# A change to a kernel

A Trainium2 kernel in raw Bass. Each change is traced through the code before it is run; then its result is given, and at the end why.

## The inputs

From the reference program:

~~~python
kernel_name = 'mk_conv_attn_hybrid_d2_conv_nchw256_r2_5fb6e2'
~~~

The reference program's inputs, by name, type and shape:

~~~text
x: float32 [8, 128, 32, 32]
L0_conv_bn_gamma: float32 [128]
L0_conv_bn_beta: float32 [128]
L0_conv_bn_mean: float32 [128]
L0_conv_bn_var: float32 [128]
L0_conv_dw_w: float32 [128]
L0_conv_pw_w: float32 [384, 128]
L0_conv_out_w: float32 [128, 128]
L0_conv_out_b: float32 [128]
L1_attn_w_qkv: float32 [384, 128]
L1_attn_w_proj: float32 [128, 128]
L1_attn_qn_w: float32 [2]
L1_attn_kn_w: float32 [2]
L1_ffn_Wr: float32 [128, 8]
L1_ffn_br: float32 [8]
L1_ffn_W1: float32 [8, 128, 128]
L1_ffn_b1: float32 [8, 128]
L1_ffn_g1: float32 [8, 128]
L1_ffn_be1: float32 [8, 128]
L1_ffn_m1: float32 [8, 128]
L1_ffn_v1: float32 [8, 128]
L1_ffn_W2: float32 [8, 128, 128]
L1_ffn_b2: float32 [8, 128]
L1_ffn_g2: float32 [8, 128]
L1_ffn_be2: float32 [8, 128]
L1_ffn_m2: float32 [8, 128]
L1_ffn_v2: float32 [8, 128]
L1_ffn_Wo: float32 [8, 128, 128]
L1_ffn_bo: float32 [8, 128]
~~~

## The kernel

This version passes the check below. Parts that the changes do not touch are left out, as marked.

~~~python
from contextlib import ExitStack
import concourse.bass as bass
from concourse import mybir
F32 = mybir.dt.float32
BF16 = mybir.dt.bfloat16
ACT = mybir.ActivationFunctionType
ALU = mybir.AluOpType
AX_X = mybir.AxisListType.X
ds = bass.ds
P = 128
B = 8
H = W = 32
T = H * W
HALF = T // 2
NT = T // P
NH0 = 4
D0 = P // NH0
NH1 = P // 2
NHB = B * NH1
NE = 8
HG = 4
NG = NHB // HG
BN_EPS0 = 1e-5
LN_EPS = 1e-5
RMS_EPS = 1e-6
BN_EPS = 1e-3
SCALE0 = D0 ** -0.5
SCALE1 = 2 ** -0.5
GUARD = 60.0
BIG = 3.0e38
INC = 16
QS = 256
STEPS = T // QS
SUB = 8
TURN = 2 * STEPS * SUB
GK = W
RB = P // GK
L_MOVE = NH0
L_EXP = 9
L_SUM = 10
L_NORM = 23
L_PV = 24
L_OUT = L_PV + SUB
TAIL = L_OUT
STACK = 12
QROWS, KROWS = STACK + 3, STACK
UNITS = [(j, t) for j in range(NT) for t in range(j, NT)]
UPC = 3
CHUNKS = [UNITS[i:i + UPC] for i in range(0, len(UNITS), UPC)]
NC = len(CHUNKS)
CW = UPC * HG * P
PRING = 6
VW = 44
def runs(chunk, split_half):
    out = []
    for i, (j, t) in enumerate(chunk):
        if out and out[-1][1] == j and out[-1][2] + out[-1][3] == t and not (
                split_half and t == NT // 2):
            out[-1][3] += 1
        else:
            out.append([i, j, t, 1])
    return out
CHUNK_A = max(c for c, ch in enumerate(CHUNKS) if any(t < NT // 2 for _, t in ch))
PARAMS = ["L1_ffn_b1", "L1_ffn_g1", "L1_ffn_be1", "L1_ffn_m1", "L1_ffn_v1",
          "L1_ffn_b2", "L1_ffn_g2", "L1_ffn_be2", "L1_ffn_m2", "L1_ffn_v2"]
VECTORS = ["L0_conv_bn_gamma", "L0_conv_bn_beta", "L0_conv_bn_mean", "L0_conv_bn_var",
           "L0_conv_dw_w", "L0_conv_out_b"]
NPR = NE * len(PARAMS) + len(VECTORS)
def hybrid_kernel(nc, a, out):
    x_v = a["x"].rearrange("b c h w -> c b (h w)")
    out_v = out.rearrange("b c h w -> c b (h w)")
    parts0 = nc.dram_tensor("parts0", (B, 6, P, T), BF16, kind="Internal").ap()
    values0 = nc.dram_tensor("values0", (B, P, T), F32, kind="Internal").ap()
    qstack = nc.dram_tensor("qstack", (QROWS, NHB, T), BF16, kind="Internal").ap()
    kstack = nc.dram_tensor("kstack", (KROWS, NHB, T), BF16, kind="Internal").ap()
    attn1 = nc.dram_tensor("attn1", (NHB, 3, T), F32, kind="Internal").ap()
    with ExitStack() as ctx:
        def sb(name, shape, dt=F32):
            return ctx.enter_context(nc.sbuf_tensor(name, shape, dt))
        def sem(name):
            return ctx.enter_context(nc.semaphore(name))
        X = sb("X", [P, B, T])
        WT = sb("WT", [P, 8 * P])
# ... lines 84 to 86 left out
        PT = sb("PT", [P, NPR])
        CV = sb("CV", [P, 64])
# ... lines 89 to 91 left out
        bo = sb("bo", [NE, P])
        eps_c = sb("eps_c", [P, 5])
        sel = sb("sel", [P, NE, P])
        Yall = sb("Yall", [P, B, T])
# ... lines 96 to 98 left out
            def __init__(self, at=0):
                self.at = at
# ... lines 101 to 117 left out
        cut = Cut()
        WR = cut([8, P])
        PRr = cut([P])
        cut = Cut(8 * 1024)
# ... lines 122 to 125 left out
        cut = Cut()
# ... lines 127 to 130 left out
        RS = [cut([NH0, QS], BF16) for _ in range(2)]
# ... lines 132 to 139 left out
        cut = Cut()
# ... lines 141 to 154 left out
        cut = Cut(in_c)
        Qs = [Yall[:, 2 + 2 * k:4 + 2 * k, :].rearrange("p b t -> p (b t)").bitcast(BF16)
              .rearrange("p (h t) -> p h t", h=HG) for k in range(2)]
        Ks = [Yall[:, 6:8, :].rearrange("p b t -> p (b t)").bitcast(BF16).rearrange("p (h t) -> p h t", h=HG),
              cut([HG, T], BF16)]
        Vg = [cut([NT, VW]) for _ in range(2)]
        PR1 = [cut([CW]) for _ in range(PRING)]
        Oe = [Yall[:, 0, :], Yall[:, 1, :]]
        cut = Cut()
        exc = [cut([T]) for _ in range(2)]
        esq = cut([T])
        edev = cut([NT])
        edev_t = cut([P])
        num = [[cut([T]) for _ in range(2)] for _ in range(2)]
        den = [cut([T]) for _ in range(2)]
        rden = [cut([T]) for _ in range(2)]
        expand = cut([2, P])
        xsum = cut([T])
        cut = Cut(cut.at)
        W1, W2, Wo = [cut([NE, P]) for _ in range(3)]
        wB = cut([NE, T])
        wT = cut([T])
        lg = cut([NT, NE])
        lw = cut([NT, NE])
        lm = cut([NT])
        h1 = [cut([HALF]) for _ in range(2)]
        h2 = [cut([HALF]) for _ in range(2)]
        h2w = [cut([HALF]) for _ in range(2)]
        res = [cut([HALF]) for _ in range(2)]
        ps = ctx.enter_context(nc.psum_tensor("ps", [P, 8 * HALF], F32))
        def bank(k, n=1):
            return ps[:, k * HALF:(k + n) * HALF]
        c_scale0, c_bias0, c_wq, c_ck, c_t = 0, 1, 2, 4, 6
        c_A1, c_B1, c_A2, c_B2, c_sd = 8, 16, 24, 32, 40
        def cv(c, n=1):
            return CV[:, c:c + n]
        def param(name):
            if name in PARAMS:
                k = NE * PARAMS.index(name)
                return PT[:, k:k + NE]
            k = NE * len(PARAMS) + VECTORS.index(name)
            return PT[:, k:k + 1]
        def wt(what):
            k, n = {"q0": (0, P), "k0": (P, P), "v0": (2 * P, P), "out": (3 * P, P),
                    "qk1": (4 * P, 2 * P), "v1": (6 * P, P), "proj": (7 * P, P)}[what]
            return WT[:, k:k + n]
        w_loaded, ffn_w_loaded = sem("w_loaded"), sem("ffn_w_loaded")
# ... lines 202 to 220 left out
        c_stored = [sem("c_stored_low"), sem("c_stored_high")]
        ones_set, c_kept = sem("ones_set"), sem("c_kept")
        e_pe, e_dve, e_act = [sem(n) for n in ("e_pe", "e_dve", "e_act")]
        e_pe_next, e_dve_next, e_den = sem("e_pe_next"), sem("e_dve_next"), sem("e_den")
        e_sum = sem("e_sum")
        e_loaded, e_set = [sem("e_loaded_even"), sem("e_loaded_odd")], sem("e_set")
        d_init, d_init_k = sem("d_first_slot_set"), sem("d_more_slots_set")
        d_vinit = sem("d_value_slots_set")
        d_loaded = [sem("d_loaded_even"), sem("d_loaded_odd")]
        d_qk, d_exp, d_mask, d_pv = [sem(n) for n in ("d_scores", "d_exp", "d_mask", "d_pv")]
        d_v, d_ev = sem("d_values"), sem("d_copied_out")
        d_stored = [sem("d_stored_even"), sem("d_stored_odd")]
        f_mm, f_dve, f_exp, f_set = [sem(n) for n in ("f_mm", "f_dve", "f_exp", "f_set")]
        f_wbps, f_wbA, f_wbV = sem("f_wb_product"), sem("f_wb_copied_act"), sem("f_wb_copied_dve")
        g_h1, g_r1, g_h2, g_r2 = [sem(n) for n in ("g_h1", "g_relu1", "g_h2", "g_relu2")]
        g_w, g_y3, g_y, g_res = [sem(n) for n in ("g_weighted", "g_third", "g_sum", "g_res")]
        out_stored = [sem("out_stored_low"), sem("out_stored_high")]
        W_LOADS = 4 + len(PARAMS) + len(VECTORS) + 3
        FFN_LOADS = 5
        K_LOADS, Q_LOADS = 6, 6
        RS_LOADS = 3 * NH0
        NSTEP = B * STEPS
        C_STORES = 13
        MASKS = [2 * sum(j == t for j, t in ch) for ch in CHUNKS]
        def wait(eng, s, v):
            if isinstance(v, int) and v <= 0:
                return
            eng.wait_ge(s, v)
        def peeled(eng, n, body):
            body(0)
            with eng.Fori(1, n) as i:
                body(i)
        def turns(eng, body):
            body(0, range(TURN))
            with eng.Fori(1, B // 2) as i:
                body(i, range(TURN))
            body(B // 2, range(TAIL + 1))
        def in_range(i, k, lag):
            if not isinstance(i, int):
                return True
            return 0 <= i * TURN + k - lag < B // 2 * TURN
        def wait_moved(eng, i, st):
            if isinstance(i, int) and i * 2 * STEPS + st < 0:
                return
            eng.wait_ge(rs_loaded[st % 2], i * (STEPS * RS_LOADS * INC) + (st // 2 + 1) * (RS_LOADS * INC))
        class Steps:
            def __init__(self, s, names):
                self.s, self.names = s, names
            def after(self, eng, i, name):
                wait(eng, self.s, i * len(self.names) + self.names.index(name) + 1)
        def turn_parts(i):
            return i < B // 2, i > 0
        def turns_c(eng, body):
            for i in range(B // 2 + 1):
                body(i)
        two = (0, 1)
        five = range(5)
        CN = Steps(c_pe_next, ["z", "mean"])
        CX = Steps(c_dve_next, ["x"])
        CP = Steps(c_pe, ["var", "turn", "wide", "val"])
        CD = Steps(c_dve, ["xc", "rec", "xn"])
        CA = Steps(c_act, ["sq", "sd", "turned", "cv"])
        RP = Steps(r_pe, ["q", "k"])
        RD = Steps(r_dve, ["rq", "rk", "n0", "n1", "n2", "n3", "rest0", "rest1", "rest2", "rest3", "guard", "rest4"])
        RA = Steps(r_act, [f"s{k}" for k in range(4)] + ["sd0", "sd1", "abs0", "abs1"]
                   + [f"{n}{k}" for n in ("hi", "mid") for k in range(4)] + ["hi4", "mid4"])
        RG = Steps(r_pool, ["ss0", "ss1", "p0", "p1", "bound", "own"] + [f"lo{k}" for k in five])
        EN = Steps(e_pe_next, ["den", "z", "mean"])
        EX = Steps(e_dve_next, ["y", "x"])
        EP = Steps(e_pe, ["var", "turn", "wide"])
        ED = Steps(e_dve, ["xc", "rec", "xn"])
        ES = Steps(e_sum, ["sum"])
        EA = Steps(e_act, ["sq", "sd", "turned"])
        def hi_plane(k):
            return 3 * k
        def half(ap, th):
            return ap[:, th * HALF:(th + 1) * HALF]
        def flat(ap):
            return ap.rearrange("p n t -> p (n t)")
        block = ctx.enter_context(nc.Block())
        @block.sync
        def _(sp):
# ... lines 303 to 317 left out
            sp.dma_start(X[:, 2:B, :], x_v[:, 2:B, :]).then_inc(x_loaded_rest, INC)
            sp.dma_start(Wr[:, :], a["L1_ffn_Wr"]).then_inc(ffn_w_loaded, INC)
            sp.dma_start(bo[:, :], a["L1_ffn_bo"]).then_inc(ffn_w_loaded, INC)
            def store_parts(i):
                for par in range(2):
                    b = i * 2 + par
                    sp.wait_ge(a_lo, b * 2 + 2)
                    sp.dma_start(parts0[ds(b, 1)].rearrange("o k p t -> p (o k) t"), parts[par])\
                        .then_inc(a_stored[par], INC)
                    sp.dma_start(values0[ds(b, 1)].rearrange("o p t -> p (o t)"), v_out[par])\
                        .then_inc(a_stored[par], INC)
            with sp.Fori(0, B // 2 - 1) as i:
                store_parts(i)
            def load_k(b, par):
                for tile, kinds in ((K1, (3, 4, 3)), (K2, (5, 3, 4))):
                    for r, kind in enumerate(kinds):
                        src = parts0[ds(b, 1), kind].rearrange("o (n i) t -> i (o n) t", n=NH0)
                        sp.dma_start(tile[par][D0 * r:D0 * (r + 1), :, :], src).then_inc(k_loaded[par], INC)
            def load_q(b, th):
                for tile, kinds in ((Q1, (0, 0, 1)), (Q2, (0, 2, 1))):
                    for r, kind in reversed(list(enumerate(kinds))):
                        src = parts0[ds(b, 1), kind, :, th * HALF:(th + 1) * HALF]\
                            .rearrange("o (n i) t -> i (o n) t", n=NH0)
                        sp.dma_start(tile[th][D0 * r:D0 * (r + 1), :, :], src).then_inc(q_loaded[th], INC)
            def load_v(b, par):
                sp.dma_start(V0[par], values0[ds(b, 1)].rearrange("o p t -> p (o t)")).then_inc(v_loaded[par], INC)
            def feed(i, last=False):
                for st in range(2 * STEPS):
                    g = i * (2 * STEPS) + st
# ... lines 347 to 377 left out
            def store_stacks(i, th):
                RG.after(sp, i * 2 + th, "lo4")
                pl = planes[th]
                def rows(dram, r, k):
                    return dram[r:r + k, ds(i * P, P), th * HALF:(th + 1) * HALF].rearrange("r h t -> h r t")
                for d in range(2):
                    q, k, r = hi_plane(d), hi_plane(2 + d), 6 * d
                    sp.dma_start(rows(qstack, r, 3), pl[:, q:q + 1, :].to_broadcast([P, 3, HALF]))\
                        .then_inc(c_stored[th], INC)
                    sp.dma_start(rows(qstack, r + 3, 2), pl[:, q + 1:q + 2, :].to_broadcast([P, 2, HALF]))\
                        .then_inc(c_stored[th], INC)
                    sp.dma_start(rows(qstack, r + 5, 1), pl[:, q + 2:q + 3, :]).then_inc(c_stored[th], INC)
                    sp.dma_start(rows(kstack, r, 3), pl[:, k:k + 3, :]).then_inc(c_stored[th], INC)
                    sp.dma_start(rows(kstack, r + 3, 2), pl[:, k:k + 2, :]).then_inc(c_stored[th], INC)
                    sp.dma_start(rows(kstack, r + 5, 1), pl[:, k:k + 1, :]).then_inc(c_stored[th], INC)
                g = hi_plane(4)
                sp.dma_start(rows(qstack, STACK, 3), pl[:, g:g + 3, :]).then_inc(c_stored[th], INC)
            with sp.Fori(0, B // 2 - 1) as i:
                for th in range(2):
                    store_stacks(i, th)
            store_stacks(B // 2 - 1, 0)
            def load_group(g, par):
                sp.dma_start(Qs[par][0:QROWS, :, :], qstack[:, ds(g * HG, HG), :]).then_inc(d_loaded[par], INC)
                sp.dma_start(Ks[par][0:KROWS, :, :], kstack[:, ds(g * HG, HG), :]).then_inc(d_loaded[par], INC)
            def store_group(g, par):
                sp.wait_ge(d_ev, g * 2 + 2)
                for j in range(HG):
                    sp.dma_start(attn1[ds(g * HG + j, 1)].rearrange("o r t -> (o r) t"),
                                 Oe[par][32 * j:32 * j + 3, :]).then_inc(d_stored[par], INC)
            for th in range(2):
                sp.wait_ge(c_stored[th], (B // 2 - 1) * C_STORES * INC)
            sp.wait_ge(d_init, 1)
            sp.wait_ge(d_init_k, 1)
# ... lines 411 to 414 left out
            for th in range(2):
                sp.wait_ge(c_stored[th], B // 2 * C_STORES * INC)
            with sp.Fori(0, NG // 2 - 1) as i:
                for par in range(2):
                    g = i * 2 + par
                    sp.wait_ge(d_qk, g * NC + NC)
                    load_group(g + 2, par)
                    store_group(g, par)
            for par in range(2):
                store_group(NG - 2 + par, par)
            for par in range(2):
                sp.wait_ge(d_stored[par], NG // 2 * HG * INC)
            sp.wait_ge(d_pv, NG * NC)
            def load_pair(i, slot):
                if i > 1:
                    EN.after(sp, 2 * i - 3, "z")
                for par in range(2):
                    for d in range(2):
                        sp.dma_start(num[slot][par][d:P:2, :], attn1[ds((i * 2 + par) * NH1, NH1), d, :])\
                            .then_inc(e_loaded[slot], INC)
                sp.dma_start(den[slot], attn1[ds(i * P, P), 2, :]).then_inc(e_loaded[slot], INC)
            for i in range(B // 2):
                load_pair(i, i % 2)
                if i == 1:
                    for w, name in ((W1, "L1_ffn_W1"), (W2, "L1_ffn_W2"), (Wo, "L1_ffn_Wo")):
                        sp.dma_start(w, a[name].rearrange("e d h -> d e h")).then_inc(ffn_w_loaded, INC)
            with sp.Fori(0, B) as i:
                for th in range(2):
                    sp.wait_ge(g_res, i * 2 + th + 1)
                    sp.dma_start(out_v[:, ds(i, 1), th * HALF:(th + 1) * HALF].rearrange("p o t -> p (o t)"),
                                 res[th]).then_inc(out_stored[th], INC)
            for th in range(2):
                sp.wait_ge(out_stored[th], B * INC)
        @block.gpsimd
        def _(pool):
# ... lines 450 to 456 left out
            pool.affine_select(out=ident[:, :], in_=ident[:, :], compare_op=ALU.not_equal, fill=1.0, base=0,
                               pattern=[[-1, P]], channel_multiplier=1).then_inc(ident_set, 1)
            pool.affine_select(out=causal[:, :], in_=causal[:, :], compare_op=ALU.is_ge, fill=0.0, base=0,
                               pattern=[[1, P]], channel_multiplier=-1).then_inc(ident_set, 1)
            pool.memset(sel[0:NE, :, :], 0.0).then_inc(f_set, 1)
            pool.wait_ge(f_set, 1)
            pool.affine_select(out=sel[0:NE, :, :], in_=sel[0:NE, :, :], compare_op=ALU.not_equal, fill=1.0,
                               base=0, pattern=[[-1, NE], [0, P]], channel_multiplier=1).then_inc(f_set, 1)
            pool.wait_ge(f_set, 2)
            pool.wait_ge(ident_set, 4)
            made = [0]
            def constant(ins):
                made[0] += 1
                ins.then_inc(b_const, 1)
                pool.wait_ge(b_const, made[0])
# ... lines 472 to 494 left out
            def pool_b(i):
                for par in range(2):
                    g = i * 2 + par
                    pool.wait_ge(b_rmid, g + 1)
                    if par:
                        pool.wait_ge(rs_loaded[0], i * (RS_LOADS * INC) + RS_LOADS * INC)
                    else:
                        wait(pool, rs_loaded[1], i * (RS_LOADS * INC))
                    pool.tensor_tensor(rec_parts[:, 2, :], rec_rest, rec_parts[:, 1, :], ALU.subtract).then_inc(b_rlo, 1)
# ... lines 504 to 506 left out
            def pool_c(i):
                for par in range(2):
# ... lines 509 to 511 left out
                    if back:
                        for k in range(2):
                            RA.after(pool, m, f"s{2 * k + 1}")
                            pool.tensor_tensor(ss[k], ss[k], sqa[k], ALU.add).then_inc(r_pool, 1)
                        RD.after(pool, m, "n3")
                        pool.tensor_tensor(tmp[2], q0, k0, ALU.mult).then_inc(r_pool, 1)
                        pool.tensor_tensor(tmp[3], q1, k1, ALU.mult).then_inc(r_pool, 1)
                        RA.after(pool, m, "abs1")
                        pool.tensor_tensor(tmp[0], tmp[0], tmp[1], ALU.add).then_inc(r_pool, 1)
                        RG.after(pool, m, "p1")
                        pool.tensor_tensor(tmp[2], tmp[2], tmp[3], ALU.add).then_inc(r_pool, 1)
                    if back:
                        for k in range(5):
                            RA.after(pool, m, f"mid{k}")
                            r = hi_plane(k)
                            pool.tensor_tensor(planes[par][:, r + 2, :], rst[k], planes[par][:, r + 1, :],
                                               ALU.subtract).then_inc(r_pool, 1)
                    if n == B - 1:
                        CN.after(pool, B - 1, "z")
                        pool.memset(Qs[0], 0.0).then_inc(d_init, 1)
            turns_c(pool, pool_c)
            pool.wait_ge(d_vinit, 2)
            CA.after(pool, B - 1, "cv")
            def group_values(g, par):
                pool.tensor_copy(Vg[par][:, :, 0:3 * HG], V1[:, :, ds(g * (3 * HG), 3 * HG)]).then_inc(d_v, 1)
            def pool_d(i):
                for par in range(2):
                    g = i * 2 + par
                    wait(pool, d_pv, g * NC - NC)
                    group_values(g, par)
            peeled(pool, NG // 2, pool_d)
            pool.wait_ge(d_pv, NG * NC)
            pool.memset(expand, 0.0).then_inc(e_set, 1)
            pool.memset(xsum, 0.0).then_inc(e_set, 1)
            pool.wait_ge(e_set, 2)
            for par in range(2):
                e_v = expand[:, par, :].rearrange("p (h d) -> p h d", d=2)
                pool.affine_select(out=e_v, in_=e_v, compare_op=ALU.not_equal, fill=1.0, base=-NH1 * par,
                                   pattern=[[-1, NH1], [0, 2]], channel_multiplier=1).then_inc(e_set, 1)
        @block.scalar
        def _(act):
            act.wait_ge(w_turned, 1)
            w = bank(0, 2)
            act.activation(WT[:, 0:3 * P].rearrange("p (s n i) -> p n s i", s=3, n=NH0),
                           w[:, 0:3 * P].rearrange("p (n s i) -> p n s i", s=3, n=NH0), ACT.Copy).then_inc(w_copied, 1)
# ... lines 557 to 562 left out
            def act_a(i):
                for par in range(2):
                    b = i * 2 + par
                    wait(act, a_stored[par], i * (2 * INC))
                    for k in range(2):
                        act.wait_ge(a_mm, b * 3 + k + 1)
                        act.activation(parts[par][:, 3 * k, :], bank(2 * k, 2), ACT.Copy).then_inc(a_hi, 1)
                    act.wait_ge(a_mm, b * 3 + 3)
                    act.activation(v_out[par], bank(4, 2), ACT.Copy).then_inc(a_hi, 1)
                    for k in range(2):
                        act.wait_ge(a_rest, b * 2 + k + 1)
                        act.activation(parts[par][:, 3 * k + 1, :], rest0[k], ACT.Copy).then_inc(a_hi, 1)
# ... lines 575 to 579 left out
            def act_b(i, subs):
                for k in subs:
                    K = i * TURN + k
# ... lines 583 to 617 left out
            def act_c(i):
                for par in range(2):
# ... lines 620 to 651 left out
                    if back:
                        for k in range(2):
                            RD.after(act, m, f"n{k}")
                            act.activation(tmp[k], nrm[k], ACT.Abs, scale=cv(c_ck + k)).then_inc(r_act, 1)
                        wait(act, c_stored[par], (i - 1) * (C_STORES * INC))
                        for k in range(4):
                            RD.after(act, m, f"n{k}")
# ... lines 659 to 670 left out
            def act_d(i):
                for par in range(2):
                    for c in range(NC):
                        k = i * (2 * NC) + (par * NC + c)
                        s = (par * NC + c) % 2
                        act.wait_ge(d_qk, k + 1)
                        wait(act, d_pv, k - (PRING - 1))
                        act.activation(PR1[(par * NC + c) % PRING], bank(UPC * s, UPC), ACT.Exp).then_inc(d_exp, 1)
            peeled(act, NG // 2, act_d)
# ... lines 680 to 693 left out
                def relu2(k):
                    n, e = i * (2 * NE) + k, k % NE
                    act.wait_ge(g_h2, n + 1)
                    wait(act, g_w, n - 1)
                    act.activation(h2[k % 2], bank(2 + k % 2), ACT.Relu, bias=cv(c_B2 + e),
                                   scale=cv(c_A2 + e)).then_inc(g_r2, 1)
# ... lines 700 to 710 left out
        def _(pe):
# ... lines 712 to 736 left out
            def sums_of(i, k, K):
                if in_range(i, k, L_SUM):
                    c = (k - L_SUM) % TURN
                    kb, sl = c % SUB, c // SUB % 2
                    if kb == 0:
                        wait(pe, b_summed, i * (2 * STEPS) + (k - L_SUM) // SUB)
                    pe.wait_ge(b_exp, K * 2 + (2 - 2 * L_SUM))
                    for n in range(NH0):
                        mm = pe.matmul(bank(7)[GK * n:GK * (n + 1), 0:QS],
                                       window[:, GK - RB - RB * kb:2 * GK - RB - RB * kb], E0[sl][:, kb, n, :],
                                       start=kb == 0, stop=kb == SUB - 1, skip_group_check=True)
                    mm.then_inc(b_sum, 1)
            def pe_b(i, subs):
                for k in subs:
                    K = i * TURN + k
# ... lines 752 to 814 left out
            def image(ap, n, th):
                return ap[:, n, th * HALF:(th + 1) * HALF]
            def variance(squares, b, t_sem):
                for t in range(NT):
                    mm = pe.matmul(bank(b)[:, t:t + 1], squares[:, t * P:(t + 1) * P], mean_w[:, 0:1],
                                   start=True, stop=True)
                mm.then_inc(t_sem, 1)
            def widen(rows, b, t_sem):
                for t in range(NT):
                    mm = pe.matmul(bank(b, 2)[:, t * P:(t + 1) * P], sel[0:NT, t, :], rows[0:NT, :],
                                   start=True, stop=True)
                mm.then_inc(t_sem, 1)
            def project(n):
                CD.after(pe, n - 1, "xc")
                for th in range(2):
                    mm = pe.matmul(bank(th), wt("out"), image(Yall, n, th), start=True, stop=True)
                mm.then_inc(c_pe_next, 1)
            def mean_of(n):
                CX.after(pe, n, "x")
                for th in range(2):
                    mm = pe.matmul(bank(th), mean_w[:, :], image(X, n, th), start=True, stop=True)
                mm.then_inc(c_pe_next, 1)
            def queries_keys(m):
                RD.after(pe, m - 1, "n3")
                CD.after(pe, m // 2 * 2 + 1, "xn")
                pe.wait_ge(c_kept, m // 2 + 1)
                xns = [(half(xn[0], 0), xn_high)[m % 2], half(xn[1], m % 2)]
                for k in range(4):
                    for im in range(2):
                        mm = pe.matmul(bank(4 + k)[NH1 * im:NH1 * (im + 1), :],
                                       wt("qk1")[:, NH1 * k:NH1 * (k + 1)], xns[im], start=True, stop=True)
                    if k % 2:
                        mm.then_inc(r_pe, 1)
# ... lines 848 to 871 left out
            pe.wait_ge(b_out, NSTEP)
            pe.wait_ge(f_set, 2)
            project(0)
            mean_of(0)
            turns_c(pe, pe_c)
            RD.after(pe, B - 1, "n3")
            def scores1(i, par, c):
                if c == 0:
                    pe.wait_ge(d_loaded[par], i * (2 * INC) + 2 * INC)
                wait(pe, d_exp, i * (2 * NC) + (par * NC + c - 1))
                at = UPC * ((par * NC + c) % 2)
                for h in range(HG - 1):
# ... lines 884 to 891 left out
            def values1(i, par, c):
                g = i * 2 + par
                if MASKS[c]:
                    pe.wait_ge(d_mask, g * sum(MASKS) + sum(MASKS[:c + 1]))
                else:
                    pe.wait_ge(d_exp, g * NC + (c + 1))
                if c == 0:
                    pe.wait_ge(d_v, g + 1)
                    wait(pe, d_ev, g * 2 - 1)
                if c == 1:
                    wait(pe, d_ev, g * 2)
                pr = PR1[(par * NC + c) % PRING]
                for s, j, t, n in runs(CHUNKS[c], True):
                    high = t >= NT // 2
                    first = j == 0 and t in (0, NT // 2)
                    last = (j, t + n) in ((NT // 2 - 1, NT // 2), (NT - 1, NT))
                    o = bank(7 if high else 6)[:, (t - high * NT // 2) * P:(t + n - high * NT // 2) * P]
                    for h in range(HG):
                        if h < HG - 1:
                            rhs = pr[:, h * HALF + s * P:h * HALF + (s + n) * P]
                        else:
                            rhs = pr.rearrange("p (u c) -> p u c", u=UPC)[:, s:s + n, UPC * P:HG * P]
                        mm = pe.matmul(o[32 * h:32 * (h + 1), :], Vg[par][:, j, 3 * h:3 * h + 32], rhs,
                                       start=first, stop=last, skip_group_check=True)
                mm.then_inc(d_pv, 1)
            def pe_d(i, first=False, last=False):
                for k in range(2 * NC):
                    nk = k + 2
                    if nk < 2 * NC:
                        scores1(i, nk // NC, nk % NC)
                    elif not last:
                        scores1(i + 1, 0, nk - 2 * NC)
                    if k:
                        values1(i, (k - 1) // NC, (k - 1) % NC)
                    elif not first:
                        values1(i - 1, 1, NC - 1)
# ... lines 928 to 930 left out
            with pe.Fori(1, NG // 2 - 1) as i:
                pe_d(i)
            pe_d(NG // 2 - 1, last=True)
            values1(NG // 2 - 1, 1, NC - 1)
            pe.wait_ge(d_exp, NG * NC)
            pe.wait_ge(d_ev, 2 * NG)
            pe.wait_ge(e_set, 4)
            def divisors(n):
                par, slot = n % 2, n // 2 % 2
                pe.wait_ge(e_den, n // 2 + 1)
                EX.after(pe, n - 1, "y")
                for th in range(2):
                    mm = pe.matmul(bank(th), expand[:, par, :], half(rden[slot], th), start=True, stop=True)
                mm.then_inc(e_pe_next, 1)
            def attended(n):
                par, slot = n % 2, n // 2 % 2
                EX.after(pe, n, "y")
                EX.after(pe, n - 1, "x")
                for th in range(2):
                    mm = pe.matmul(bank(2 + th), wt("proj"), half(num[slot][par], th), start=True, stop=True)
                mm.then_inc(e_pe_next, 1)
            def attended_mean(n):
                EX.after(pe, n, "x")
                ED.after(pe, n - 1, "xc")
                for th in range(2):
                    mm = pe.matmul(bank(4 + th), mean_w[:, :], half(X[:, n, :], th), start=True, stop=True)
                mm.then_inc(e_pe_next, 1)
# ... lines 958 to 960 left out
            for n in range(B):
# ... lines 962 to 973 left out
                if n + 1 < B:
                    attended_mean(n + 1)
            pe.wait_ge(ffn_w_loaded, FFN_LOADS * INC)
            ES.after(pe, B - 1, "sum")
            for t in range(NT):
                mm = pe.matmul(bank(0)[:, t * NE:(t + 1) * NE], xsum[:, t * P:(t + 1) * P], Wr[:, :],
                               start=True, stop=True)
            mm.then_inc(f_mm, 1)
            pe.wait_ge(f_dve, 6)
            for t in range(NT):
                mm = pe.transpose(bank(2, 2)[0:NE, t * P:(t + 1) * P], lw[:, t, :], ident[:, :])
            mm.then_inc(f_mm, 1)
            pe.wait_ge(f_dve, 7)
            pe.wait_ge(f_set, 2)
            for e in range(NE):
                wait(pe, f_wbA if e % 2 == 0 else f_wbV, e // 2)
                for th in range(2):
                    mm = pe.matmul(bank(4 + 2 * (e % 2) + th), sel[0:NE, e, :], wT[0:NE, th * HALF:(th + 1) * HALF],
                                   start=True, stop=True)
                mm.then_inc(f_wbps, 1)
            pe.wait_ge(f_wbA, NE // 2)
            pe.wait_ge(f_wbV, NE // 2)
            def pe_f(i):
                def second(k):
                    n = i * (2 * NE) + k
                    pe.wait_ge(g_r1, n + 1)
                    wait(pe, g_r2, n - 1)
                    pe.matmul(bank(2 + k % 2), W2[:, k % NE, :], h1[k % 2], start=True, stop=True).then_inc(g_h2, 1)
                def third(k):
                    n, th, e = i * (2 * NE) + k, k // NE, k % NE
                    pe.wait_ge(g_w, n + 1)
                    if e == 0:
                        wait(pe, g_res, i * 2 + (th - 1))
                    pe.matmul(bank(4 + th), Wo[:, e, :], h2w[k % 2], start=e == 0, stop=False).then_inc(g_y3, 1)
                    if e == NE - 1:
                        pe.matmul(bank(4 + th), bo[:, :], wT[0:NE, th * HALF:(th + 1) * HALF],
                                  start=False, stop=True).then_inc(g_y, 1)
                for k in range(2 * NE):
                    n = i * (2 * NE) + k
                    wait(pe, g_r1, n - 1)
                    th = k // NE
                    pe.matmul(bank(k % 2), W1[:, k % NE, :],
                              Yall[:, ds(i, 1), th * HALF:(th + 1) * HALF].rearrange("p o t -> p (o t)"),
                              start=True, stop=True).then_inc(g_h1, 1)
                    if k >= 1:
                        second(k - 1)
                    if k >= 2:
                        third(k - 2)
                second(2 * NE - 1)
                third(2 * NE - 2)
                third(2 * NE - 1)
            peeled(pe, B, pe_f)
        @block.vector
        def _(dve):
            dve.wait_ge(w_turned, 2)
            dve.tensor_copy(PT[:, :], bank(2)[:, 0:NPR]).then_inc(param_step, 1)
            dve.wait_ge(param_step, 1)
            dve.tensor_scalar(cv(c_sd, NE), param("L1_ffn_v1"), BN_EPS, None, ALU.add).then_inc(param_step, 1)
            dve.tensor_scalar(cv(c_sd + NE, NE), param("L1_ffn_v2"), BN_EPS, None, ALU.add)
            dve.tensor_scalar(cv(c_sd + 2 * NE), param("L0_conv_bn_var"), BN_EPS0, None, ALU.add)\
                .then_inc(param_step, 1)
            step = [3]
            def chain(ins):
                step[0] += 1
                ins.then_inc(param_step, 1)
                dve.wait_ge(param_step, step[0])
# ... lines 1040 to 1056 left out
            def dve_a(i):
                for par in range(2):
                    b = i * 2 + par
                    wait(dve, a_mm, b * 3 - 3)
                    dve.tensor_scalar(xbn[par], X[:, ds(b, 1), :].rearrange("p o t -> p (o t)"), cv(c_scale0),
                                      cv(c_bias0), ALU.mult, ALU.add).then_inc(a_bn, 1)
                    for k in range(2):
                        dve.wait_ge(a_hi, b * 5 + (k + 1))
                        wait(dve, a_lo, b * 2 + (k - 1))
                        dve.tensor_tensor(rest0[k], bank(2 * k, 2), parts[par][:, 3 * k, :],
                                          ALU.subtract).then_inc(a_rest, 1)
# ... lines 1068 to 1072 left out
            def dve_b(i, subs):
                for k in subs:
                    K = i * TURN + k
# ... lines 1076 to 1098 left out
            def residual(n):
                CN.after(dve, n, "z")
                dve.scalar_tensor_tensor(X[:, n, :], bank(0, 2), param("L0_conv_out_b"), X[:, n, :],
                                         ALU.add, ALU.add).then_inc(c_dve_next, 1)
            def dve_c(i):
                for par in range(2):
# ... lines 1105 to 1139 left out
                    if back:
                        def rest(k):
                            RA.after(dve, m, f"hi{k}")
                            RG.after(dve, m - 1, f"lo{k}")
                            dve.tensor_tensor(rst[k], nrm[k], planes[par][:, hi_plane(k), :], ALU.subtract)\
                                .then_inc(r_dve, 1)
                        for k in range(4):
                            rest(k)
                        RG.after(dve, m, "own")
                        dve.scalar_tensor_tensor(guard, tmp[2], GUARD, tmp[0], ALU.add, ALU.min).then_inc(r_dve, 1)
                        rest(4)
            residual(0)
# ... lines 1152 to 1157 left out
            def copy_out(i, par, hh):
                g = i * 2 + par
                if hh == 0:
                    wait(dve, d_stored[par], i * (HG * INC))
                    dve.wait_ge(d_pv, g * NC + (CHUNK_A + 1))
                else:
                    dve.wait_ge(d_pv, g * NC + NC)
                dve.tensor_copy(half(Oe[par], hh), bank(6 + hh)).then_inc(d_ev, 1)
            def dve_d(i):
                for par in range(2):
                    for c in range(NC):
                        if MASKS[c]:
                            dve.wait_ge(d_exp, i * (2 * NC) + (par * NC + c + 1))
                            pr = PR1[(par * NC + c) % PRING]
                            for s, (j, t) in enumerate(CHUNKS[c]):
# ... lines 1173 to 1184 left out
                            copy_out(i, par, 0)
            peeled(dve, NG // 2, dve_d)
            copy_out(NG // 2 - 1, 1, 1)
            def summed(n):
                ED.after(dve, n, "xn")
                ES.after(dve, n - 1, "sum")
                dve.tensor_tensor(xsum, xsum, Yall[:, n, :], ALU.add).then_inc(e_sum, 1)
            def reciprocal_of(i):
                dve.wait_ge(e_loaded[i % 2], (i // 2 + 1) * 5 * INC)
                EN.after(dve, 2 * i - 3, "den")
                dve.reciprocal(rden[i % 2], den[i % 2]).then_inc(e_den, 1)
            def added(n):
                y = num[n // 2 % 2][n % 2]
                EN.after(dve, n, "den")
                dve.tensor_tensor(y, y, bank(0, 2), ALU.mult).then_inc(e_dve_next, 1)
                if n % 2 == 1 and n + 1 < B:
                    reciprocal_of(n // 2 + 1)
            def joined(n):
                EN.after(dve, n, "z")
                dve.tensor_tensor(X[:, n, :], X[:, n, :], bank(2, 2), ALU.add).then_inc(e_dve_next, 1)
            dve.wait_ge(e_set, 2)
            reciprocal_of(0)
            added(0)
            joined(0)
            for n in range(B):
                EN.after(dve, n, "mean")
                ED.after(dve, n - 2, "xn")
                dve.tensor_tensor(exc[n % 2], X[:, n, :], bank(4, 2), ALU.subtract).then_inc(e_dve, 1)
                if n + 1 < B:
                    added(n + 1)
                EA.after(dve, n, "sd")
                dve.reciprocal(edev, edev).then_inc(e_dve, 1)
                if n + 1 < B:
                    joined(n + 1)
                EP.after(dve, n, "wide")
                dve.tensor_tensor(Yall[:, n, :], exc[n % 2], bank(6, 2), ALU.mult).then_inc(e_dve, 1)
                if n:
                    summed(n - 1)
            summed(B - 1)
            def per_token(ap):
                return ap.rearrange("p (t o) -> p t o", o=1).to_broadcast([P, NT, NE])
            dve.wait_ge(f_mm, 1)
            dve.scalar_tensor_tensor(lg, bank(0)[:, 0:NT * NE].rearrange("p (t e) -> p t e", e=NE), 1.0 / B,
                                     br_b[:, :].rearrange("p (o e) -> p o e", o=1).to_broadcast([P, NT, NE]),
                                     ALU.mult, ALU.add).then_inc(f_dve, 1)
            dve.wait_ge(f_dve, 1)
            dve.reduce_max(lm, lg, AX_X).then_inc(f_dve, 1)
            dve.wait_ge(f_dve, 2)
            dve.tensor_tensor(lg, lg, per_token(lm), ALU.subtract).then_inc(f_dve, 1)
            dve.wait_ge(f_exp, 1)
            dve.reduce_sum(lm, lw, AX_X).then_inc(f_dve, 1)
            dve.wait_ge(f_dve, 4)
            dve.reciprocal(lm, lm).then_inc(f_dve, 1)
            dve.wait_ge(f_dve, 5)
            dve.tensor_tensor(lw, lw, per_token(lm), ALU.mult).then_inc(f_dve, 1)
            dve.wait_ge(f_mm, 2)
            dve.tensor_copy(wT[0:NE, :], bank(2, 2)[0:NE, :]).then_inc(f_dve, 1)
            for e in range(1, NE, 2):
                dve.wait_ge(f_wbps, e + 1)
                dve.tensor_copy(wB[:, e, :], bank(6, 2)).then_inc(f_wbV, 1)
            def dve_f(i):
                def result(th):
                    dve.wait_ge(g_y, i * 2 + (th + 1))
                    wait(dve, out_stored[th], i * INC)
                    dve.tensor_tensor(res[th], bank(4 + th),
                                      X[:, ds(i, 1), th * HALF:(th + 1) * HALF].rearrange("p o t -> p (o t)"),
                                      ALU.add).then_inc(g_res, 1)
                for k in range(2 * NE):
                    n, th, e = i * (2 * NE) + k, k // NE, k % NE
                    dve.wait_ge(g_r2, n + 1)
                    wait(dve, g_y3, n - 1)
                    dve.tensor_tensor(h2w[k % 2], h2[k % 2], half(wB[:, e, :], th), ALU.mult).then_inc(g_w, 1)
                    if k == NE + 2:
                        result(0)
                result(1)
# ... lines 1260 to 1262 left out
_INS = ["x"] + VECTORS[:5] + ["L0_conv_pw_w", "L0_conv_out_w", "L0_conv_out_b", "L1_attn_w_qkv", "L1_attn_w_proj",
        "L1_attn_qn_w", "L1_attn_kn_w", "L1_ffn_Wr", "L1_ffn_br", "L1_ffn_W1", "L1_ffn_W2", "L1_ffn_Wo",
        "L1_ffn_bo"] + PARAMS
def kernel(**inputs):
# ... lines 1267 to 1272 left out
    for name in _INS:
        a = _np.ascontiguousarray(inputs[name])
        arrays[f"in_{name}"] = a
        aps[name] = nc.dram_tensor(f"in_{name}", a.shape, _mybir.dt.from_np(a.dtype), kind="ExternalInput").ap()
    out = nc.dram_tensor("out_0", (B, P, H, W), _mybir.dt.float32, kind="ExternalOutput").ap()
# ... lines 1278 to 1281 left out
~~~

## The check

Each version is built for the chip and then run in the instruction-level simulator with its race detector on. The run must end, and the outputs must be finite and agree with the reference within bounds. A version can fail by a data race, a semaphore race, a deadlock, NaN or inf, wrong values, a read of memory that it has not written, or a refusal by the build. The simulator fills memory that was never written with NaN and refuses most reads of bytes that still belong to an earlier tile.

## Change 1, to the kernel above

~~~diff
--- before.py
+++ after.py
@@ -160,18 +160,19 @@
         Vg = [cut([NT, VW]) for _ in range(2)]
         PR1 = [cut([CW]) for _ in range(PRING)]
         Oe = [Yall[:, 0, :], Yall[:, 1, :]]
+        num = [[cut([T]) for _ in range(2)] for _ in range(2)]
+        den = [cut([T]) for _ in range(2)]
+        expand = cut([2, P])
+        W1, W2, Wo = [cut([NE, P]) for _ in range(3)]
         cut = Cut()
         exc = [cut([T]) for _ in range(2)]
         esq = cut([T])
         edev = cut([NT])
         edev_t = cut([P])
-        num = [[cut([T]) for _ in range(2)] for _ in range(2)]
-        den = [cut([T]) for _ in range(2)]
         rden = [cut([T]) for _ in range(2)]
-        expand = cut([2, P])
         xsum = cut([T])
         cut = Cut(cut.at)
-        W1, W2, Wo = [cut([NE, P]) for _ in range(3)]
+        bias_w = cut([T])
         wB = cut([NE, T])
         wT = cut([T])
         lg = cut([NT, NE])
@@ -232,8 +233,9 @@
         d_stored = [sem("d_stored_even"), sem("d_stored_odd")]
         f_mm, f_dve, f_exp, f_set = [sem(n) for n in ("f_mm", "f_dve", "f_exp", "f_set")]
         f_wbps, f_wbA, f_wbV = sem("f_wb_product"), sem("f_wb_copied_act"), sem("f_wb_copied_dve")
+        f_biased = sem("f_biased")
         g_h1, g_r1, g_h2, g_r2 = [sem(n) for n in ("g_h1", "g_relu1", "g_h2", "g_relu2")]
-        g_w, g_y3, g_y, g_res = [sem(n) for n in ("g_weighted", "g_third", "g_sum", "g_res")]
+        g_w, g_y3, g_res = [sem(n) for n in ("g_weighted", "g_third", "g_res")]
         out_stored = [sem("out_stored_low"), sem("out_stored_high")]
         W_LOADS = 4 + len(PARAMS) + len(VECTORS) + 3
         FFN_LOADS = 5
@@ -420,24 +422,27 @@
                     sp.wait_ge(d_qk, g * NC + NC)
                     load_group(g + 2, par)
                     store_group(g, par)
+            def load_pair(i, slot):
+                if i > 1:
+                    EN.after(sp, 2 * i - 3, "z")
+                for par in range(2):
+                    for d in range(2):
+                        sp.dma_start(num[slot][par][d:P:2, :], attn1[ds((i * 2 + par) * NH1, NH1), d, :])\
+                            .then_inc(e_loaded[slot], INC)
+                sp.dma_start(den[slot], attn1[ds(i * P, P), 2, :]).then_inc(e_loaded[slot], INC)
+            for par in range(2):
+                sp.wait_ge(d_stored[par], NG // 4 * HG * INC)
+            RG.after(sp, B - 1, "lo4")
+            for i in range(2):
+                load_pair(i, i)
+            for w, name in ((W1, "L1_ffn_W1"), (W2, "L1_ffn_W2"), (Wo, "L1_ffn_Wo")):
+                sp.dma_start(w, a[name].rearrange("e d h -> d e h")).then_inc(ffn_w_loaded, INC)
             for par in range(2):
                 store_group(NG - 2 + par, par)
             for par in range(2):
                 sp.wait_ge(d_stored[par], NG // 2 * HG * INC)
-            sp.wait_ge(d_pv, NG * NC)
-            def load_pair(i, slot):
-                if i > 1:
-                    EN.after(sp, 2 * i - 3, "z")
-                for par in range(2):
-                    for d in range(2):
-                        sp.dma_start(num[slot][par][d:P:2, :], attn1[ds((i * 2 + par) * NH1, NH1), d, :])\
-                            .then_inc(e_loaded[slot], INC)
-                sp.dma_start(den[slot], attn1[ds(i * P, P), 2, :]).then_inc(e_loaded[slot], INC)
-            for i in range(B // 2):
+            for i in range(2, B // 2):
                 load_pair(i, i % 2)
-                if i == 1:
-                    for w, name in ((W1, "L1_ffn_W1"), (W2, "L1_ffn_W2"), (Wo, "L1_ffn_Wo")):
-                        sp.dma_start(w, a[name].rearrange("e d h -> d e h")).then_inc(ffn_w_loaded, INC)
             with sp.Fori(0, B) as i:
                 for th in range(2):
                     sp.wait_ge(g_res, i * 2 + th + 1)
@@ -530,6 +535,14 @@
                         CN.after(pool, B - 1, "z")
                         pool.memset(Qs[0], 0.0).then_inc(d_init, 1)
             turns_c(pool, pool_c)
+            for th in range(2):
+                pool.wait_ge(c_stored[th], B // 2 * C_STORES * INC)
+            pool.memset(expand, 0.0).then_inc(e_set, 1)
+            pool.wait_ge(e_set, 1)
+            for par in range(2):
+                e_v = expand[:, par, :].rearrange("p (h d) -> p h d", d=2)
+                pool.affine_select(out=e_v, in_=e_v, compare_op=ALU.not_equal, fill=1.0, base=-NH1 * par,
+                                   pattern=[[-1, NH1], [0, 2]], channel_multiplier=1).then_inc(e_set, 1)
             pool.wait_ge(d_vinit, 2)
             CA.after(pool, B - 1, "cv")
             def group_values(g, par):
@@ -540,14 +553,10 @@
                     wait(pool, d_pv, g * NC - NC)
                     group_values(g, par)
             peeled(pool, NG // 2, pool_d)
-            pool.wait_ge(d_pv, NG * NC)
-            pool.memset(expand, 0.0).then_inc(e_set, 1)
-            pool.memset(xsum, 0.0).then_inc(e_set, 1)
-            pool.wait_ge(e_set, 2)
-            for par in range(2):
-                e_v = expand[:, par, :].rearrange("p (h d) -> p h d", d=2)
-                pool.affine_select(out=e_v, in_=e_v, compare_op=ALU.not_equal, fill=1.0, base=-NH1 * par,
-                                   pattern=[[-1, NH1], [0, 2]], channel_multiplier=1).then_inc(e_set, 1)
+            pool.wait_ge(f_dve, 8)
+            with pool.Fori(0, B) as i:
+                xi = X[:, ds(i, 1), :].rearrange("p o t -> p (o t)")
+                pool.tensor_tensor(xi, xi, bias_w, ALU.add).then_inc(f_biased, 1)
         @block.scalar
         def _(act):
             act.wait_ge(w_turned, 1)
@@ -934,7 +943,7 @@
             values1(NG // 2 - 1, 1, NC - 1)
             pe.wait_ge(d_exp, NG * NC)
             pe.wait_ge(d_ev, 2 * NG)
-            pe.wait_ge(e_set, 4)
+            pe.wait_ge(e_set, 3)
             def divisors(n):
                 par, slot = n % 2, n // 2 % 2
                 pe.wait_ge(e_den, n // 2 + 1)
@@ -984,7 +993,9 @@
                 mm = pe.transpose(bank(2, 2)[0:NE, t * P:(t + 1) * P], lw[:, t, :], ident[:, :])
             mm.then_inc(f_mm, 1)
             pe.wait_ge(f_dve, 7)
-            pe.wait_ge(f_set, 2)
+            for th in range(2):
+                mm = pe.matmul(bank(2 + th), bo[:, :], wT[0:NE, th * HALF:(th + 1) * HALF], start=True, stop=True)
+            mm.then_inc(f_mm, 1)
             for e in range(NE):
                 wait(pe, f_wbA if e % 2 == 0 else f_wbV, e // 2)
                 for th in range(2):
@@ -993,6 +1004,7 @@
                 mm.then_inc(f_wbps, 1)
             pe.wait_ge(f_wbA, NE // 2)
             pe.wait_ge(f_wbV, NE // 2)
+            pe.wait_ge(f_dve, 8)
             def pe_f(i):
                 def second(k):
                     n = i * (2 * NE) + k
@@ -1004,10 +1016,7 @@
                     pe.wait_ge(g_w, n + 1)
                     if e == 0:
                         wait(pe, g_res, i * 2 + (th - 1))
-                    pe.matmul(bank(4 + th), Wo[:, e, :], h2w[k % 2], start=e == 0, stop=False).then_inc(g_y3, 1)
-                    if e == NE - 1:
-                        pe.matmul(bank(4 + th), bo[:, :], wT[0:NE, th * HALF:(th + 1) * HALF],
-                                  start=False, stop=True).then_inc(g_y, 1)
+                    pe.matmul(bank(4 + th), Wo[:, e, :], h2w[k % 2], start=e == 0, stop=e == NE - 1).then_inc(g_y3, 1)
                 for k in range(2 * NE):
                     n = i * (2 * NE) + k
                     wait(pe, g_r1, n - 1)
@@ -1188,7 +1197,10 @@
             def summed(n):
                 ED.after(dve, n, "xn")
                 ES.after(dve, n - 1, "sum")
-                dve.tensor_tensor(xsum, xsum, Yall[:, n, :], ALU.add).then_inc(e_sum, 1)
+                if n == 0:
+                    dve.tensor_copy(xsum, Yall[:, n, :]).then_inc(e_sum, 1)
+                else:
+                    dve.tensor_tensor(xsum, xsum, Yall[:, n, :], ALU.add).then_inc(e_sum, 1)
             def reciprocal_of(i):
                 dve.wait_ge(e_loaded[i % 2], (i // 2 + 1) * 5 * INC)
                 EN.after(dve, 2 * i - 3, "den")
@@ -1202,7 +1214,6 @@
             def joined(n):
                 EN.after(dve, n, "z")
                 dve.tensor_tensor(X[:, n, :], X[:, n, :], bank(2, 2), ALU.add).then_inc(e_dve_next, 1)
-            dve.wait_ge(e_set, 2)
             reciprocal_of(0)
             added(0)
             joined(0)
@@ -1217,6 +1228,9 @@
                 if n + 1 < B:
                     joined(n + 1)
                 EP.after(dve, n, "wide")
+                if n == 0:
+                    for par in range(2):
+                        dve.wait_ge(d_stored[par], NG // 2 * HG * INC)
                 dve.tensor_tensor(Yall[:, n, :], exc[n % 2], bank(6, 2), ALU.mult).then_inc(e_dve, 1)
                 if n:
                     summed(n - 1)
@@ -1239,12 +1253,15 @@
             dve.tensor_tensor(lw, lw, per_token(lm), ALU.mult).then_inc(f_dve, 1)
             dve.wait_ge(f_mm, 2)
             dve.tensor_copy(wT[0:NE, :], bank(2, 2)[0:NE, :]).then_inc(f_dve, 1)
+            dve.wait_ge(f_mm, 3)
+            dve.tensor_copy(bias_w, bank(2, 2)).then_inc(f_dve, 1)
             for e in range(1, NE, 2):
                 dve.wait_ge(f_wbps, e + 1)
                 dve.tensor_copy(wB[:, e, :], bank(6, 2)).then_inc(f_wbV, 1)
             def dve_f(i):
                 def result(th):
-                    dve.wait_ge(g_y, i * 2 + (th + 1))
+                    dve.wait_ge(g_y3, (i * 2 + (th + 1)) * NE)
+                    dve.wait_ge(f_biased, i + 1)
                     wait(dve, out_stored[th], i * INC)
                     dve.tensor_tensor(res[th], bank(4 + th),
                                       X[:, ds(i, 1), th * HALF:(th + 1) * HALF].rearrange("p o t -> p (o t)"),
~~~

### Trace

1. The diff, hunk by hunk.
 - `num`, `den`, `expand` move from the phase E cut, and `W1/W2/Wo` from the cut after it, to the end of the phase D cut, after `PR1`. `bias_w` is new.
 - `f_biased` is new and `g_y` goes.
 - SP: `load_pair(0)`, `load_pair(1)` and the W loads move ahead of the last two `store_group` calls. The SP wait on `d_pv` goes.
 - Pool: the `expand` setup moves ahead of phase D, the `xsum` memset goes, and a bias loop over `X` is added.
 - PE: `e_set` count 3, a bias product in banks 2 and 3, a wait on `f_dve` 8, and `stop` on the eighth `Wo` product.
 - DVE: first `summed` is a copy, the `e_set` wait goes, a `d_stored` wait precedes `Yall[:, 0]`, `bias_w` is copied, and `result` waits on `g_y3` and `f_biased`.

2. Space and overlap. After `in_c`, phase D takes `Ks[1]` 8192 B, `Vg` 2816 B and `PR1` 6 × 6144 = 36864 B, which is 47872. The moved tiles add 16384 + 8192 + 1024 + 12288 = 37888, so the cut ends at `in_c` + 85760. The new E cut is exc 8192, esq 4096, edev 32, edev_t 512, rden 8192, xsum 4096 = 25120. Then come bias_w 4096, wB 32768, wT 4096, lg/lw/lm 544 and four pairs totalling 16384, giving 83008.
 Does E reach the persistent tiles? `num` starts at `in_c` + 47872. `V1` is indexed to 3 × 512 columns over 8 token blocks. If it is F32 and sits below `in_c`, that is 49152 B, and `num` begins at about 97024, above 83008. The line setting `in_c` is left out.
 The end would then be near 134912. Visible fixed tensors are X 32768, Yall 32768, WT 4096, sel 4096, and PT, CV, bo, eps about 1130, so about 74860. With about 208 KiB usable (the Trainium skill's SBUF page), about 138000 remains before the unseen small tensors. It is tight, and the total cannot be formed from printed lines.

3. Early DMA writes into the moved tiles. Could they hit phase C buffers still in use? SP has waited for all `c_stored` in both halves, so reads of `planes` have landed, and `RG.after(sp, B - 1, "lo4")` covers Pool's last phase C step. That step needs `mid4` of ACT, which needs `rest4` of DVE. PE's `queries_keys` feeds the norms before that. The chain covers the printed readers; parts of pool_c and act_c are not shown.

4. The half wait `NG // 4 * HG * INC`. NG = 128, so it is 32·4·16 = 2048 on each parity. By then 63 groups per parity are issued, up to 4032. Can a later group's partial increments fill 2048 before group 31 lands, the hazard that the Trainium skill's DMA page describes for shared semaphores? `copy_out(i, par, 0)` waits for `d_stored[par]` ≥ i·64, and `store_group` waits for `d_ev` ≥ 2g+2. Store i of a parity is therefore issued only after all i earlier ones have landed. First trip: no wait. Middle trip, i = 32: 2048 exactly. Last before SP's wait, i = 62: 3968. Only group 31 of its parity can carry the count to 2048.
 Rows: groups 0..63 fill `attn1` rows 0..255. `load_pair(0)` reads 0..127 and `load_pair(1)` 128..255. The stores still to come write rows 504..511, disjoint.

5. The remaining SP order. `load_pair(2)` follows the full 4096 on each parity and `EN.after(sp, 1, "z")`, so PE has read `num[0][1]`. `reciprocal_of(0)` has read `den[0]` by then, since the divisor products depend on it. `e_loaded[0]` reaches 80 before the second five loads are issued. Slot 1 behaves alike with image 3. The removed `d_pv` wait guarded phase D memory under `num`, and `num` now lies after `PR1`.

6. Pool's early `expand`. The memset gives `e_set` 1, the wait is 1, and two selects give 2 and 3; PE waits for 3. Could the added `c_stored` wait deadlock? SP's last `store_stacks` needs `lo4` and possibly `d_init`, both issued inside `turns_c`. SP also waits for `d_init_k`, whose setter is not printed; the printed new Pool lines before `group_values` increment only `e_set`. No cycle appears on printed lines.

7. DVE without `e_set` 2. The old wait carried Pool's `d_pv` NG·NC and the zeroed `xsum`. `copy_out(NG // 2 - 1, 1, 1)` itself waits for `d_pv` = 127·NC + NC, the same total, so PE has consumed all `Vg`, and Pool's last `V1` read happened before that through `d_v`. Writes to `rden` and `exc` over `V1` memory are ordered. `xsum` first gets `tensor_copy(xsum, Yall[:, 0, :])` over the full [P, 1024], after "xn" of image 0. `ES.after(dve, -1, ...)` gives 0 and is skipped. The next add waits for 1. No uninitialised read results.

8. `Oe` is `Yall[:, 0]` and `Yall[:, 1]`, read by the last stores. SP no longer orders these before all of phase E. DVE waits for `d_stored` 4096 on both parities before the first `Yall` write. Does SP reach those stores? It needs only `d_ev` 254 and 256 after unblocked loads, and DVE has issued both copies earlier, so the wait ends. Later `Yall` images are `Qs` and `Ks[0]`, whose reads preceded the last `d_pv`.

9. Bias product. PE waits for `f_dve` 7, when DVE has read `bank(2, 2)[0:NE]` and written `wT`. The products take `bo[:, :]` [8,128] and `wT[0:NE, half]` [8,512] into one bank each, both `start=True`. `f_mm` goes 2 → 3, DVE waits for 3, copies [P,1024] and raises `f_dve` to 8. PE waits for 8 before `W2` products use banks 2 and 3. The `wB` products use banks 4..7, so nothing collides. `bo` is covered by `FFN_LOADS` = 5: Wr, bo, W1, W2, Wo. The dropped `f_set` wait repeats one PE made earlier.

10. Pool's bias loop. Both inputs and the output are SBUF F32, legal on Pool. It follows `f_dve` 8, later than every DVE update and read of `X` in E, and PE's mean reads were awaited through `EN` "mean". Image i gives `f_biased` i+1, and `result` waits for i+1: 1, 4 at i = 3, and 8 last. Iterations touch separate images. The sum Σ w_e·bo_e enters once through X, as it formerly entered PSUM once.

11. `g_y3`: image i ends half th at (2i+th+1)·8. For i = 0 that is 8 and 16, and for i = 7, 120 and 128. `result(0)` at k = 10 needs third(7), which needs `g_w` 8, already issued. Reuse of bank 4 waits for `g_res` 2i−1, as before. `stop` at e = 7 closes the group. PE is the only incrementer, so the count names one product.

12. Weighing. The orders and counts all close on printed lines. The riskiest new access is the early `attn1` load into `num`, closed by the serialised `d_stored` chain of `copy_out` together with the 2048 wait. What remains open is the unseen `in_c` and the SBUF total, where a build refusal or an overlap could hide. The forecast is that the version passes.

Verdict before the run: it passes the check (chance of passing: 80 in 100).

### Result

The version passed the check.

## Why change 1 passed

A near version failed with a data race:

~~~text
RaceCondition: Single-core race (core 0)
WRITE(Yall) without proper synchronization with prior op READ(Yall) that updates d_stored_even to 4048, but this WRITE only waited on d_stored_even >= 4032. The prior op is SDMA packets on HWDGE queue of SP (qSPDynamicHW) engines 0,1,2 (#1456 on engine 0).
Prior Instruction I-1020 :  SP DMACopy wait:S[d_copied_out]>=254 out=[dt.float32@attn1_set+1548288:[[1024, 3], [1, 1024]]] in=[dt.float32@Yall_set:[[8192, 3], [1, 1024]]] queue=qSPDynamicHW mode=Copy oob_is_err=True cce_op=AluOpType.bypass single_packet=False ant_dge_precooked=True  update:S[d_stored_even]+=16
[cut]
~~~

From that version to this one:

~~~diff
--- before.py
+++ after.py
@@ -1229,4 +1229,7 @@
                     joined(n + 1)
                 EP.after(dve, n, "wide")
+                if n == 0:
+                    for par in range(2):
+                        dve.wait_ge(d_stored[par], NG // 2 * HG * INC)
                 dve.tensor_tensor(Yall[:, n, :], exc[n % 2], bank(6, 2), ALU.mult).then_inc(e_dve, 1)
                 if n:
~~~

The change could most easily have broken at the first phase E write of `Yall`. `Oe` is `Yall[:, 0, :]` and `Yall[:, 1, :]`, and the last two `store_group` calls read it by DMA. In the kernel before the change, SP waited for `d_stored` at 64·4·16 = 4096 on both parities before any `load_pair`. `e_loaded` then gated `reciprocal_of(0)` and all that follows on DVE. The change moves `load_pair(0)` and `load_pair(1)` ahead of those stores, so that chain no longer carries them.

The lines that keep it right are `if n == 0:` and `dve.wait_ge(d_stored[par], NG // 2 * HG * INC)`, placed before the `Yall` write. The near version lacks them, and its message names the pair. DVE's last even-parity wait was `copy_out` at i = 63, 63·64 = 4032. The store that raises `d_stored_even` to 4048 is the first of group 126: it waits for `d_copied_out` 254, and its offset 1548288 is 504·3·1024. A wait for 4096 covers all four stores of that group.

The rule comes from the code and the message: an engine's write over the source of a DMA on SP's queue must follow a wait that proves that DMA complete. The Trainium skill's DMA page agrees that only the full increment shows a transfer done. The odd-parity race is likely without the wait, since the message names only even.

On a chip. No chip run of this version is shown, and a pass in the simulator leaves that open.

The trace in hindsight. Step 8 decided it: it saw that SP no longer orders the stores before phase E, and named the `d_stored` 4096 wait. Step 12 is false where it says "The orders and counts all close on printed lines": step 2 leaves `in_c` and the SBUF total open, step 3 says parts of pool_c and act_c are not shown, and step 6 rests on an unprinted setter of `d_init_k`. The recounts of steps 2, 4, 7, 9 and 11 hold. The pass settles that the build finds space, that the early `expand` work does not hang, and that the checker finds no overlap or race in the early loads.

To carry over. When DMA loads are moved ahead of stores whose completion wait used to gate the next phase, list every buffer those stores read and check that its next writer now waits for their full completion count on each semaphore.
